# A change to a kernel

A Trainium2 kernel in Tile. Each change is traced through the code before it is run; then its result is given, and at the end why.

## The inputs

From the reference program:

~~~python
kernel_name = 'mk_seq_postln_d2_jaxref_r8_0ca6f2'
~~~

The reference program's inputs, by name, type and shape:

~~~text
L0_attn_x: float32 [8, 512, 128]
L0_attn_W_qkv: float32 [384, 128]
L0_attn_b_qkv: float32 [384]
L0_attn_W_out: float32 [128, 128]
L0_attn_b_out: float32 [128]
L0_ffn_w_gate: float32 [352, 128]
L0_ffn_w_up: float32 [352, 128]
L0_ffn_w_down: float32 [128, 352]
L1_attn_W_qkv: float32 [384, 128]
L1_attn_b_qkv: float32 [384]
L1_attn_W_proj: float32 [128, 128]
L1_attn_b_proj: float32 [128]
L1_ffn_wqkv: float32 [2, 128, 1536]
L1_ffn_q_scale: float32 [2, 64]
L1_ffn_k_scale: float32 [2, 64]
L1_ffn_wo: float32 [2, 512, 128]
L1_ffn_ln_g: float32 [2, 128]
L1_ffn_ln_b: float32 [2, 128]
L1_ffn_w1: float32 [2, 128, 682]
L1_ffn_b1: float32 [2, 682]
L1_ffn_w2: float32 [2, 341, 128]
L1_ffn_b2: float32 [2, 128]
~~~

## The kernel

This version passes the check below. Parts that the changes do not touch are left out, as marked.

~~~python
from contextlib import ExitStack
import numpy as np
import concourse.bass as bass
import concourse.tile as tile
from concourse import mybir
from concourse._compat import with_exitstack
F32 = mybir.dt.float32
F32R = mybir.dt.float32r
BF16 = mybir.dt.bfloat16
I32 = mybir.dt.int32
AF = mybir.ActivationFunctionType
ALU = mybir.AluOpType
AX = mybir.AxisListType
PSUM = bass.MemoryType.PSUM
P = 128
B, S, D = 8, 512, 128
NT = S // P
G = 4
LN_EPS = 1e-5
C_ID, C_TRI, C_SEL, C_MASK0, C_MASK, C_ROT = 0, 128, 256, 512, 640, 768
C_ALL = C_ROT + 4 * NT * 64
W_Q, W_K, W_V, W_O, W_ALL = 0, 128, 256, 384, 512
NI = 352
F_ALL = 2 * 3 * P + NI
I_CH = [(0, 128), (128, 128), (256, 96)]
HID = 341
H_CH = [(0, 128), (128, 128), (256, 85)]
HEADS, DH, INNER = 8, 64, 512
@with_exitstack
def body(ctx, tc, x, consts, rows, wa0, wa1, acols, bo, wf, wqkv, wo, w1, w2, cols, b2r, qs, ks, out):
    nc = tc.nc
    outer = ctx.enter_context(tc.tile_pool(name="outer", bufs=1))
    xn = outer.tile([P, B * NT, D], F32, name="xn")
    xs = outer.tile([P, B * NT, D], F32, name="xs")
    cst = outer.tile([P, C_ROT], F32, name="cst")
    acol = outer.tile([P, 2, 4], F32, name="acol")
    rowq = outer.tile([16, S], F32R, name="rowq")
    rowk = outer.tile([17, S], F32R, name="rowk")
    sel = outer.tile([P, 2 * P], BF16, name="sel")
    tri = outer.tile([P, P], BF16, name="tri")
    wa = [outer.tile([P, W_ALL], F32, name=f"wa{i}") for i in range(2)]
    wqkv_s = outer.tile([P, 2, 3 * INNER], F32, name="wqkv_s")
    wo_s = outer.tile([P, 2, 4, D], F32, name="wo_s")
    w1_s = outer.tile([P, 2, 2 * HID], F32, name="w1_s")
    w2_s = outer.tile([P, 2, 3, D], F32, name="w2_s")
    cols_s = outer.tile([P, 2, 8], F32, name="cols_s")
    stats = outer.tile([P, B * NT, 2], F32, name="stats")
# ... lines 48 to 52 left out
    half = outer.tile([P, NT], F32, name="half")
    nc.vector.memset(half, -0.5)
    ident = cst[:, C_ID : C_ID + P]
    nc.vector.tensor_copy(sel, cst[:, C_SEL : C_SEL + 2 * P])
    nc.vector.tensor_copy(tri, cst[:, C_TRI : C_TRI + P])
    with tc.tile_pool(name="rw", bufs=1) as once:
        raw = once.tile([17, 2, S], F32, name="raw")
# ... lines 60 to 62 left out
    held = lambda **k: tc.keep_in_program_order(nc.sync.dma_start(**k))
    def load_late():
        for b in range(1, B):
            held(out=xn[:, b * NT : (b + 1) * NT, :], in_=xv[:, b])
        held(out=cst[:, C_MASK0:C_ROT], in_=consts[:, C_MASK0:C_ROT])
        held(out=wa[1], in_=wa1)
        held(out=wqkv_s, in_=wqkv.rearrange("l p f -> p l f"))
        held(out=wo_s, in_=wo.rearrange("l (c p) d -> p l c d", p=P))
        held(out=w1_s, in_=w1.rearrange("l p f -> p l f"))
        held(out=w2_s, in_=w2.rearrange("l (c p) d -> p l c d", p=P))
        held(out=cols_s, in_=cols)
    def add_and_stats(pool, ps, base, b, c0, n):
        i0 = b * NT + c0
        nc.vector.tensor_tensor(xs[:, i0 : i0 + n, :], ps, base[:, i0 : i0 + n, :], ALU.add)
        bn = pool.tile([P, n, 6], F32, tag="bn", name="bn", bufs=2)
        for c in range(n):
            nc.vector.bn_stats(bn[:, c, :], xs[:, i0 + c, :])
        for c in range(n):
            nc.vector.bn_aggr(stats[:, i0 + c, :], bn[:, c, :])
    def layernorm(pool, b, on_act=False):
        r = pool.tile([P, NT], F32, tag="rstd", name="rstd", bufs=2)
        nc.gpsimd.tensor_scalar_add(r, stats[:, b * NT : (b + 1) * NT, 1], LN_EPS)
        nc.gpsimd.tensor_tensor(r, r, half, ALU.pow)
        if on_act:
            m = pool.tile([P, NT], F32, tag="mr", name="mr", bufs=2)
            nc.gpsimd.tensor_tensor(m, stats[:, b * NT : (b + 1) * NT, 0], r, ALU.mult)
            nc.gpsimd.tensor_scalar_mul(m, m, -1.0)
            for c in range(NT):
                i = b * NT + c
                nc.scalar.activation(xn[:, i, :], xs[:, i, :], AF.Identity, bias=m[:, c : c + 1], scale=r[:, c : c + 1])
            return
        for c in range(NT):
            i = b * NT + c
            nc.gpsimd.tensor_scalar(
                xn[:, i, :], xs[:, i, :], stats[:, i, 0:1], r[:, c : c + 1], ALU.subtract, ALU.mult
            )
    def attention(li, alibi, qs_, ks_, late=None):
        w, col = wa[li], acol[:, li]
        mm = lambda *a, **k: tc.keep_in_program_order(nc.tensor.matmul(*a, **k))
        tr = lambda *a, **k: tc.keep_in_program_order(nc.tensor.transpose(*a, **k))
        with ExitStack() as st:
            pool = lambda name, bufs, **k: st.enter_context(tc.tile_pool(name=f"{name}{li}", bufs=bufs, **k))
            const, work = pool("ac", 1), pool("aw", 2)
            dram = pool("ad", 2, space=bass.MemoryType.DRAM)
            p_s, p_t, p_av = pool("as", 3, space=PSUM), pool("at", 4, space=PSUM), pool("aav", 1, space=PSUM)
            bank = lambda name: p_t.tile([P, S], F32, tag="t", name=name)
            bvb = const.tile([P, P], F32, name="bvb")
            nc.vector.tensor_copy(bvb, col[:, 3:4].broadcast_to([P, P]))
            crow = const.tile([P, P], F32, name="crow")
            nc.scalar.dma_start(out=crow, in_=bo[li].partition_broadcast(P))
            qb = const.tile([P, 1], F32, name="qb")
            nc.vector.tensor_tensor(qb, col[:, 0:1], col[:, 1:2], ALU.mult)
            va = []
            for i in range(2):
                v = const.tile([P, NT, 16, 32], F32, name=f"va{i}")
                nc.gpsimd.memset(v, 0.0)
                nc.gpsimd.memset(v[:, :, :, 8:9], 1.0)
                va.append(v)
            def begin_x(b, h):
                ps = bank("xt_ps")
                for c in range(NT):
                    tr(ps[:, c * P : (c + 1) * P], xn[:, b * NT + c, :], ident)
                h["xT"] = work.tile([P, S], F32, tag="xT", name="xT", bufs=1)
                nc.vector.tensor_copy(h["xT"], ps)
            def begin_qk(b, h, n):
                ps = bank("qk_ps")
                mm(ps, lhsT=w[:, n * P : (n + 1) * P], rhs=h["xT"], start=True, stop=True)
                t = work.tile([P, S], F32, tag=f"x{n}", name="x", bufs=1)
                if n == 0:
                    nc.scalar.activation(t, ps, AF.Identity, bias=qb, scale=col[:, 0:1])
                else:
                    nc.scalar.activation(t, ps, AF.Identity, bias=col[:, 2:3])
                parts = work.tile([P, 2, S], F32R, tag=f"hl{n}", name="parts", bufs=1)
                hi, lo = parts[:, 0, :], parts[:, 1, :]
                nc.gpsimd.tensor_copy(hi, t)
                nc.gpsimd.tensor_tensor(lo, t, hi.bitcast(F32), ALU.subtract)
                far = dram.tile([2, 2, 64, S], F32R, tag=f"far{n}", name="far")
                for j in range(2):
                    nc.sync.dma_start(
                        out=far[j].bitcast(F32).rearrange("a c t -> c a t"), in_=parts[64 * j : 64 * j + 64].bitcast(F32)
                    )
                h["far", n] = far
            def load_qk(b, h, n, part):
                dst, pp = (qs_, ks_)[n][b % 2], slice(4 * part, 4 * part + 4)
                for j in range(2):
                    both = h["far", n][j].bitcast(F32).rearrange("a (p d) t -> a d p t", d=8)
                    for r in range(4):
                        at = 64 * j + 8 * r
                        nc.sync.dma_start(
                            out=dst[at : at + 8, pp].bitcast(F32), in_=both[r // 2 if n == 0 else r % 2][:, pp]
                        )
            def begin_v(b, h):
                h["o"] = work.tile([P, NT, P], F32, tag="o", name="o", bufs=3)
                ps = bank("v_ps").rearrange("p (c d) -> p c d", c=NT)
                for c in range(NT):
                    mm(ps[:, c, :], lhsT=h["xT"][:, c * P : (c + 1) * P], rhs=w[:, W_V : W_V + P], start=True, stop=True)
                nc.scalar.copy(va[b % 2][:, :, :, 0:8], ps.rearrange("p c (h d) -> p c h d", d=8))
            def with_bias(b):
                for c in range(NT):
                    nc.gpsimd.tensor_tensor(xs[:, b * NT + c, :], xn[:, b * NT + c, :], crow, ALU.add)
            def corrected(ps, lo, at, stop):
                for a in range(2):
                    for j in range(2):
                        r = slice(64 * j, 64 * j + 64)
                        mm(
                            ps[j][:, lo + 64 * a : lo + 64 * a + 64], lhsT=sel[r, a * P : (a + 1) * P],
                            rhs=tri[r, at : at + 64], start=False, stop=stop and a == 1, skip_group_check=True,
                        )
            def step(u, i, v, k):
                if u:
                    blk, pp = i // 2, i % 2
                    p, lo = 2 * u["g"] + pp, (i // 2) * P
                    q, kk = qs_[u["b"] % 2], ks_[u["b"] % 2]
                    ps = [p_s.tile([P, S], F32, tag="s", name="s_ps") for j in range(2)]
                    for j in range(2):
                        r = slice(64 * j, 64 * j + 63)
                        mm(
                            ps[j], lhsT=q[r, p, lo : lo + P], rhs=kk[r, p, :], start=True, stop=not alibi,
                            skip_group_check=True,
                        )
                if v:
                    vp, vlo = 2 * v["g"] + k % 2, (k // 2) * P
                    q, kk = qs_[v["b"] % 2], ks_[v["b"] % 2]
                    ts = [bank("t_ps") for j in range(2)]
                    for j in range(2):
                        r = slice(64 * j, 64 * j + 64)
                        mm(
                            ts[j], lhsT=kk[r, vp, vlo : vlo + P], rhs=q[r, vp, :], start=True, stop=not alibi,
                            skip_group_check=True,
                        )
                if u:
                    if alibi:
                        corrected(ps, lo, 0, True)
                    if i == 0:
                        u["m"] = work.tile([P, 2, 2, NT], F32, tag="m", name="m")
                    for j in range(2):
                        nc.vector.tensor_reduce(u["m"][:, j, pp, blk : blk + 1], ps[j], AX.X, ALU.max)
                if v:
                    if alibi:
                        corrected(ts, vlo, 64, True)
                    for j in range(2):
                        e = work.tile([P, S], F32, tag="e", name="e", bufs=13)
                        nc.scalar.activation(e, ts[j], AF.Exp, scale=float(SLOPES[2 * vp + j]) if alibi else 1.0)
                        v["e"].append(e)
            def shift(u):
                ps = bank("m_ps")[0:16, 0:P]
                tr(ps, u["m"].rearrange("p j a c -> p (j a c)"), ident)
                mt = work.tile([16, P], F32R, tag="mt", name="mt")
                nc.scalar.copy(mt, ps)
                q, g = qs_[u["b"] % 2], u["g"]
                for j in range(2):
                    at = 64 * j + 63
                    nc.gpsimd.dma_start(
                        out=q[at : at + 1, 2 * g : 2 * g + 2, :].bitcast(F32).rearrange("o a (c t) -> o (a c) t", t=P),
                        in_=mt[8 * j : 8 * j + 8, :].bitcast(F32),
                    )
            def values(u, blk):
                if blk == 0:
                    u["av"] = p_av.tile([P, S], F32, tag="av", name="av")
                for r in range(4):
                    mm(
                        u["av"][32 * r : 32 * r + 32, :], lhsT=va[u["b"] % 2][:, blk, 4 * u["g"] + r, :],
                        rhs=u["e"][4 * blk + r], start=(blk == 0), stop=(blk == NT - 1),
                    )
                if blk == NT - 1:
                    u["avs"] = work.tile([P, S], F32, tag="avs", name="avs")
                    nc.scalar.copy(u["avs"], u["av"])
            def divide(u):
# ... lines 231 to 233 left out
                den = work.tile([P, NT, 4], F32, tag="den", name="den")
                nc.vector.reciprocal(den, ps[:, :, :, 8])
                g = u["g"]
                nc.vector.tensor_tensor(
                    u["h"]["o"][:, :, g * 32 : (g + 1) * 32].rearrange("p c (r d) -> p c r d", d=8),
                    ps[:, :, :, 0:8],
                    den.unsqueeze(3).broadcast_to([P, NT, 4, 8]),
                    ALU.mult,
                )
                u["e"] = u["av"] = u["avs"] = None
            def end_o(h):
                ps = bank("ot_ps")
                for c in range(NT):
                    tr(ps[:, c * P : (c + 1) * P], h["o"][:, c, :], ident)
                h["oT"] = work.tile([P, S], F32, tag="oT", name="oT", bufs=1)
                nc.vector.tensor_copy(h["oT"], ps)
            def end_y(b, h):
                ps = bank("y_ps").rearrange("p (c d) -> p c d", c=NT)
                for c in range(NT):
                    mm(
                        ps[:, c, :], lhsT=h["oT"][:, c * P : (c + 1) * P], rhs=w[:, W_O : W_O + P], start=True, stop=True
                    )
                add_and_stats(work, ps, xs, b, 0, NT)
                layernorm(work, b)
            LAG, NU = 16, 2 * NT
            todo = {}
            later = lambda s, f, *a: todo.setdefault(s, []).append((f, a))
            batch, units = [{} for _ in range(B)], []
            for n in range(B * G):
                b, g = divmod(n, G)
                units.append({"b": b, "g": g, "h": batch[b], "e": []})
                s, z = n * NU, n * NU + LAG
                later(s + 9, shift, units[n])
                later(z + 12, divide, units[n])
                for blk in range(NT):
                    later(z + 2 * blk + 4, values, units[n], blk)
                if g == 0 and b + 1 < B:
                    early = max(s - 10, 1)
                    later(early, begin_x, b + 1, batch[b + 1])
                    later(early + 2, begin_qk, b + 1, batch[b + 1], 0)
                    later(early + 4, begin_qk, b + 1, batch[b + 1], 1)
                    for part in range(2):
                        for j in range(2):
                            later(s + 6 + 12 * part + 2 * j, load_qk, b + 1, batch[b + 1], j, part)
                    later(s + 20, begin_v, b + 1, batch[b + 1])
                    later(s + 20, with_bias, b + 1)
                if g == G - 1:
                    later(z + 15, end_o, batch[b])
                    later(z + 18, end_y, b, batch[b])
            begin_x(0, batch[0])
            begin_qk(0, batch[0], 0)
            begin_qk(0, batch[0], 1)
            for part in range(2):
                for j in range(2):
                    load_qk(0, batch[0], j, part)
            begin_v(0, batch[0])
            ps = bank("c_ps")[:, 0:P]
            mm(ps, lhsT=bvb, rhs=w[:, W_O : W_O + P], start=True, stop=True)
            nc.vector.tensor_tensor(crow, ps, crow, ALU.add)
            with_bias(0)
            if late:
                late()
            for s in range(B * G * NU + LAG + 20):
                n, i = divmod(s, NU)
                m, k = divmod(s - LAG, NU)
                step(units[n] if n < B * G else None, i, units[m] if 0 <= m < B * G else None, k)
                for f, a in todo.pop(s, []):
                    f(*a)
            assert not todo
    def ffn0():
        with ExitStack() as st:
            pool = lambda name, bufs, **k: st.enter_context(tc.tile_pool(name=f"f{name}", bufs=bufs, **k))
            const, work = pool("c", 1), pool("w", 2)
            p_g, p_t = pool("g", 2, space=PSUM), pool("t", 4, space=PSUM)
            def quantized(src, n, tag):
                nb = n // 16
                blocks = lambda t: t.rearrange("p (n k) -> p n k", k=16)
                over = lambda t: t.unsqueeze(2).broadcast_to([P, nb, 16])
                tile_ = lambda name, w: work.tile([P, w], F32, tag=f"{name}{tag}", name=name)
                sc, inv, y, m = tile_("sc", nb), tile_("inv", nb), tile_("y", n), tile_("m", n)
                nc.vector.tensor_reduce(sc, blocks(src), AX.X, ALU.max, apply_absolute_value=True)
                nc.vector.tensor_scalar(sc, sc, float(np.float32(1.0) / np.float32(6.0)), 1e-12, ALU.mult, ALU.max)
                nc.vector.reciprocal(inv, sc)
                nc.vector.tensor_scalar_mul(inv, inv, 1.0 - 2.0**-23)
                nc.gpsimd.tensor_tensor(blocks(y), blocks(src), over(inv), ALU.mult)
                nc.vector.tensor_single_scalar(m.bitcast(I32), y.bitcast(I32), 0x7F800000, ALU.bitwise_and)
                nc.vector.tensor_scalar(m, m, 1.0, 1.5 * 2.0**22, ALU.max, ALU.mult)
                nc.vector.tensor_tensor(y, y, m, ALU.add)
                nc.vector.tensor_tensor(y, y, m, ALU.subtract)
                nc.gpsimd.tensor_tensor(blocks(y), blocks(y), over(sc), ALU.mult)
                return y
            wgu = const.tile([P, 2, NI], F32, name="wgu")
            wd = const.tile([P, 3, D], F32, name="wd")
            wraw = const.tile([P, F_ALL], F32, name="wraw")
            nc.sync.dma_start(out=wraw, in_=wf)
            for j in range(2):
                wq = quantized(wraw[:, j * 3 * P : (j + 1) * 3 * P], 3 * P, "w")
                ps = p_t.tile([P, 3 * P], F32, tag="tr", name="w_ps")
                for c in range(3):
                    nc.tensor.transpose(ps[:, c * P : (c + 1) * P], wq[:, c * P : (c + 1) * P], ident)
                nc.scalar.copy(wgu[:, j, :], ps[:, 0:NI])
            wq = quantized(wraw[:, 6 * P : F_ALL], NI, "w")
            ps = p_t.tile([P, 3, P], F32, tag="tr", name="wd_ps")
            for c, (at, n) in enumerate(I_CH):
                nc.tensor.transpose(ps[0:n, c, :], wq[:, at : at + n], ident)
            for c, (at, n) in enumerate(I_CH):
                nc.scalar.copy(wd[0:n, c, :], ps[0:n, c, :])
            def begin(b):
                return quantized(xn[:, b * NT : (b + 1) * NT, :].rearrange("p c d -> p (c d)"), S, "x")
            def gated(b, xq):
                ps = p_t.tile([P, S], F32, tag="tr", name="xq_ps")
                for c in range(NT):
                    nc.tensor.transpose(ps[:, c * P : (c + 1) * P], xq[:, c * P : (c + 1) * P], ident)
                xqT = work.tile([P, S], F32, tag="xqT", name="xqT")
                nc.scalar.copy(xqT, ps)
                hq = []
                for half in range(2):
                    h = work.tile([P, 2, NI], F32, tag="h", name="h")
                    for t in range(2):
                        c = 2 * half + t
                        gp = p_g.tile([P, NI], F32, tag="g", name="gp")
                        up = p_g.tile([P, NI], F32, tag="u", name="up")
                        for j, ps in enumerate((gp, up)):
                            nc.tensor.matmul(
                                ps, lhsT=xqT[:, c * P : (c + 1) * P], rhs=wgu[:, j, :], start=True, stop=True
                            )
                        si = work.tile([P, NI], F32, tag="si", name="si")
                        nc.scalar.activation(si, gp, AF.Silu)
                        nc.vector.tensor_tensor(h[:, t, :], up, si, ALU.mult)
                    hq.append(quantized(h.rearrange("p t i -> p (t i)"), 2 * NI, "h"))
                return hq
            def down(b, hq):
                for half in range(2):
                    hT = work.tile([P, 3, 2, P], F32, tag="hT", name="hT")
                    for c, (at, n) in enumerate(I_CH):
                        ps = p_t.tile([P, 2, P], F32, tag="tr", name="hq_ps")
                        for t in range(2):
                            nc.tensor.transpose(ps[0:n, t, :], hq[half][:, t * NI + at : t * NI + at + n], ident)
                        nc.scalar.copy(hT[0:n, c], ps[0:n])
                    yp = p_t.tile([P, 2, D], F32, tag="tr", name="yp")
                    for t in range(2):
                        for c, (at, n) in enumerate(I_CH):
                            nc.tensor.matmul(
                                yp[:, t, :], lhsT=hT[0:n, c, t, :], rhs=wd[0:n, c, :], start=(c == 0), stop=(c == 2)
                            )
                    add_and_stats(work, yp, xn, b, 2 * half, 2)
                layernorm(work, b, on_act=True)
            xq = begin(0)
            before = None
            for b in range(B):
                hq = gated(b, xq)
                if b + 1 < B:
                    xq = begin(b + 1)
                if before:
                    down(*before)
                before = (b, hq)
            down(*before)
    def ffn1():
        mm = lambda *a, **k: tc.keep_in_program_order(nc.tensor.matmul(*a, **k))
        tr = lambda *a, **k: tc.keep_in_program_order(nc.tensor.transpose(*a, **k))
        act = lambda *a, **k: tc.keep_in_program_order(nc.scalar.activation(*a, **k))
        copy = lambda *a: tc.keep_in_program_order(nc.scalar.copy(*a))
        with ExitStack() as st:
            pool = lambda name, bufs, **k: st.enter_context(tc.tile_pool(name=f"l{name}", bufs=bufs, **k))
            const = pool("c", 1)
            p_qk, p_s, p_b = pool("q", 1, space=PSUM), pool("s", 1, space=PSUM), pool("b", 4, space=PSUM)
            bank = lambda name: p_b.tile([P, S], F32, tag="b", name=name)
            tiles = lambda t: t.rearrange("p (c d) -> p c d", c=NT)
            heads = lambda t: t.rearrange("p (h d) -> p h d", h=HEADS)
            PAD, K = 64, 2 * B
            tab = const.tile([P, 2, 2, 2, NT, DH], F32, name="tab")
            identb = const.tile([P, P], BF16, name="identb")
            nc.vector.tensor_copy(identb, ident)
            mask = const.tile([P, 2, 4, P], BF16, name="mask")
            for i, at in enumerate((C_MASK0, C_MASK)):
                nc.vector.tensor_copy(mask[:, i], cst[:, at : at + P].unsqueeze(1).broadcast_to([P, 4, P]))
            b2 = const.tile([P, 2, D], F32, name="b2")
            for l in range(2):
                nc.sync.dma_start(out=b2[:, l, :], in_=b2r[l].partition_broadcast(P))
            kTs = []
            for i in range(2):
                t = const.tile([P, 4, PAD + S], F32, name=f"kT{i}")
                nc.gpsimd.memset(t[:, :, 0:PAD], 0.0)
                kTs.append(t)
            with tc.tile_pool(name="lr", bufs=1) as once:
                rot = once.tile([P, 4, NT, DH], F32, name="rot")
                nc.sync.dma_start(out=rot.rearrange("p a c d -> p (a c d)"), in_=consts[:, C_ROT:C_ALL])
                sc = once.tile([P, 2, 2, DH], F32, name="sc")
# ... lines 422 to 447 left out
            def shifted(src, name):
                h = work.tile([P, NT, D], F32, tag=name, name=name, bufs=1)
                nc.gpsimd.memset(h[0:1, 0, 64:128], 0.0)
                for at, n in ((0, 112), (112, 15)):
                    nc.sync.dma_start(out=h[at + 1 : at + 1 + n, :, 64:128], in_=src[at : at + n, :, 64:128])
                nc.sync.dma_start(out=h[0:1, 1:NT, 64:128], in_=src[P - 1 : P, 0 : NT - 1, 64:128])
                nc.sync.dma_start(out=h[:, :, 0:64], in_=src[:, :, 0:64])
                return h
            def transposed(src, name, bufs):
                ps = bank(name)
                for c in range(NT):
                    tr(ps[:, c * P : (c + 1) * P], src[:, c, :], ident)
                t = work.tile([P, S], F32, tag=name, name=name, bufs=bufs)
                copy(t, ps)
                return t
            def rows_of(k):
                return slice((k % B) * NT, (k % B + 1) * NT)
            def proj(k, c, h):
                l = k // B
                if c == 0:
                    item[k]["ss"] = work.tile([P, NT, 2 * HEADS], F32, tag="ss", name="ss")
                ps = p_qk.tile([P, 2, INNER], F32, tag="qk", name="qk_ps")
# ... lines 470 to 474 left out
                sq = work.tile([P, 2 * INNER], F32, tag="sq", name="sq", bufs=1)
                act(sq, ps.rearrange("p n f -> p (n f)"), AF.Square)
                r = work.tile([P, 2, INNER], F32, tag="r", name="r", bufs=6)
                t2 = work.tile([P, 2, INNER], F32, tag="t2", name="t2")
# ... lines 479 to 495 left out
            def inverse_root(k):
                ss = item[k]["ss"].rearrange("p c h -> p (c h)")
                y, t = (work.tile([P, NT * 2 * HEADS], F32, tag=n, name=n) for n in ("nrm", "nt"))
                nc.vector.tensor_scalar_max(ss, ss, 1e-24)
                nc.vector.tensor_single_scalar(y.bitcast(I32), ss.bitcast(I32), 1, ALU.logical_shift_right)
                nc.vector.tensor_single_scalar(y.bitcast(I32), y.bitcast(I32), 0x7FFFFFFF, ALU.bitwise_xor)
                nc.vector.tensor_scalar_mul(y, y, 1.8352575e-20)
                for i in range(3):
                    nc.vector.scalar_tensor_tensor(t, ss, -0.5, y, ALU.mult, ALU.mult)
                    nc.vector.tensor_tensor(t, t, y, ALU.mult)
                    nc.vector.scalar_tensor_tensor(y, t, 1.5, y, ALU.add, ALU.mult)
                item[k]["nrm"] = y.rearrange("p (c n h) -> p c n h", c=NT, n=2)
            def k_norm(k, c, h):
                r = h["r"]
                nc.gpsimd.tensor_tensor(
                    heads(r[:, 1]), heads(r[:, 1]), item[k]["nrm"][:, c, 1, :].unsqueeze(2).broadcast_to([P, HEADS, DH]),
                    ALU.mult,
                )
            def operands(k, c, h):
                r = h.pop("r")
                h["qT"] = work.tile([P, 4, P], F32, tag="qT", name="qT")
                for n, dst in ((0, h["qT"]), (1, kTs[k % 2][:, :, PAD + c * P : PAD + (c + 1) * P])):
                    ps = tiles(bank("t_ps"))
                    for i in range(4):
                        tr(ps[:, i, :], r[:, n, i * P : (i + 1) * P], ident)
                    copy(dst, ps)
            def scores(k, c, h):
                kT, qT = kTs[k % 2], h.pop("qT")
                sp = [p_s.tile([P, 4, P], F32, tag=f"s{s}", name="sp") for s in range(2)]
# ... lines 525 to 535 left out
                m = work.tile([P, 2, 4], F32, tag="m", name="m")
# ... lines 537 to 541 left out
                pw = work.tile([P, 2, 4, P], F32, tag="pw", name="pw", bufs=3)
                den = work.tile([P, 2, 4], F32, tag="den", name="den")
# ... lines 544 to 555 left out
            def v_of(k, c, h):
# ... lines 557 to 561 left out
                v = work.tile([P, INNER], F32, tag="v", name="v", bufs=4)
                even = work.tile([P, INNER], F32, tag="ve", name="ve", bufs=4)
# ... lines 564 to 571 left out
            def weights_T(k, c, h):
                pw = h.pop("pw")
                h["pT"] = work.tile([P, 2, 4, P], F32, tag="pT", name="pT")
                for s in range(2):
                    ps = tiles(bank("p_ps"))
                    for pr in range(4):
                        tr(ps[:, pr, :], pw[:, s, pr, :], ident)
                    nc.vector.tensor_copy(h["pT"][:, s], ps)
            def values(k, c, h):
# ... lines 581 to 591 left out
                h["oT"] = work.tile([P, 4, P], F32, tag="oT", name="oT")
# ... lines 593 to 612 left out
            def normed(k):
                l, h = k // B, shifted(xs[:, rows_of(k), :], "hn")
                x = xs[:, rows_of(k), :]
                st_ = work.tile([P, NT, 2], F32, tag="st", name="st")
                bn = work.tile([P, NT, 6], F32, tag="bnh", name="bnh")
# ... lines 618 to 621 left out
                r = work.tile([P, NT], F32, tag="rh", name="rh")
# ... lines 623 to 632 left out
            def normed_T(k):
                item[k]["nT"] = transposed(item[k].pop("hn"), "nT", 1)
            def geglu(k):
                l, nT = k // B, item[k]["nT"]
                u = work.tile([P, 3, S], F32, tag="u", name="u", bufs=2)
                for c, (at, n) in enumerate(H_CH):
                    gp, ap = bank("gp"), bank("ap")
                    for ps, o in ((gp, HID), (ap, 0)):
                        mm(ps[0:n], lhsT=w1_s[:, l, o + at : o + at + n], rhs=nT, start=True, stop=True)
                    act(u[0:n, c, :], gp[0:n], AF.Gelu, bias=cols_s[0:n, l, 3 + c : 4 + c])
                    nc.vector.scalar_tensor_tensor(
                        u[0:n, c, :], ap[0:n], cols_s[0:n, l, c : c + 1], u[0:n, c, :], ALU.add, ALU.mult
                    )
                item[k]["u"] = u
            def finished(b):
                bn = work.tile([P, NT, 6], F32, tag="bnf", name="bnf")
                for c in range(NT):
                    nc.vector.bn_stats(bn[:, c, :], xs[:, b * NT + c, :])
                for c in range(NT):
                    nc.vector.bn_aggr(stats[:, b * NT + c, :], bn[:, c, :])
                layernorm(work, b)
                nc.sync.dma_start(out=ov[:, b], in_=xn[:, b * NT : (b + 1) * NT, :])
            ov = out.rearrange("b (c p) d -> p b c d", p=P)
            def load(k):
                item[k]["h"] = shifted((xs if k >= B else xn)[:, rows_of(k), :], "hq")
            def load_T(k):
                item[k]["hT"] = transposed(item[k].pop("h"), "hT", 3)
            LAST = NT * K
            def at_(j, f):
                if 0 <= j < LAST:
                    f(*divmod(j, NT), chunk[j])
            load(0)
            load_T(0)
            for t in range(LAST + 15):
# ... lines 667 to 672 left out
                at_(t, proj)
                if c == 1 and 0 <= k - 3 < K:
                    normed_T(k - 3)
                if c == 2 and 0 <= k - 3 < K:
                    geglu(k - 3)
                if c == 3 and k + 1 < K:
                    load_T(k + 1)
                at_(t - 5, scores)
                sums(t - 8, t - 15)
                at_(t - 7, values)
                if c == 3 and 0 <= k - 2 < K:
                    normed(k - 2)
    with tc.tile_pool(name="ops", bufs=1) as ops:
        qs_, ks_ = ([ops.tile([P, 8, S], F32R, name=f"{n}{i}") for i in range(2)] for n in "qk")
        for i in range(2):
            nc.vector.memset(qs_[i].bitcast(F32), 0.0)
            nc.gpsimd.memset(ks_[i].bitcast(F32), 0.0)
        def constant_rows(i, start):
            for j in range(2):
                for t, at, src in ((ks_[i], 63, rowk[16:17]), (qs_[i], 32, rowq), (ks_[i], 32, rowk[0:16])):
                    n = src.shape[0]
                    start(
                        out=t[64 * j + at : 64 * j + at + n].bitcast(F32),
                        in_=src.bitcast(F32).unsqueeze(1).broadcast_to([n, 8, S]),
                    )
        def first_late():
            constant_rows(1, held)
            load_late()
        constant_rows(0, nc.sync.dma_start)
        attention(0, True, qs_, ks_, first_late)
        for i in range(2):
            for j in range(2):
                nc.gpsimd.memset(ks_[i][64 * j + 32 : 64 * j + 48].bitcast(F32), 0.0)
        ffn0()
        attention(1, False, qs_, ks_)
    ffn1()
SLOPES = np.power(np.float32(2.0), np.float32(8.0) * np.arange(0, -16, -1, dtype=np.float32) / np.float32(16)).astype(
    np.float32
)
def _constants():
    p, f = np.arange(P)[:, None], np.arange(P)[None, :]
    c = np.zeros((P, C_ALL), np.float32)
    c[:, C_ID : C_ID + P] = p == f
    i = p % 64
# ... lines 717 to 722 left out
    c[:, C_MASK0 : C_MASK0 + P] = np.where(seen & ((p >= 64) | (f >= 64)), 0.0, -1e30)
    half = np.arange(0, DH, 2, dtype=np.float32)
    inv_freq = np.float32(1.0) / np.float32(10000.0) ** (half / np.float32(DH))
    t = np.arange(S, dtype=np.float32)
    freqs = (t[:, None] * inv_freq[None, :]).astype(np.float64)
    base = (half + np.float32(0.4 * DH)) / np.float32(1.4 * DH)
    power = (t - S // 2) / np.float32(32.0)
    scale = base.astype(np.float64)[None, :] ** power.astype(np.float64)[:, None]
    cos, sin = np.cos(freqs), np.sin(freqs)
    for n, sc in enumerate((8.0 * scale, 1.0 / scale)):
        for k, (a, z) in enumerate(((cos, cos), (-sin, sin))):
            tab = np.concatenate([a * sc, z * sc], 1).reshape(NT, P, DH).transpose(1, 0, 2)
            at = C_ROT + (2 * n + k) * NT * DH
            c[:, at : at + NT * DH] = tab.reshape(P, NT * DH)
    at, blk = np.arange(S) - S // 2, np.arange(S) // 64
# ... lines 738 to 744 left out
def _attention_layout(w_qkv, b_qkv, w_out):
    order = np.arange(P).reshape(8, 2, 8).transpose(1, 0, 2).reshape(-1)
    w = np.zeros((P, W_ALL), np.float32)
    w[:, W_Q : W_Q + P] = w_qkv[0:P][order].T
    w[:, W_K : W_K + P] = w_qkv[P : 2 * P][order].T
    w[:, W_V : W_V + P] = w_qkv[2 * P :].T
    w[:, W_O : W_O + P] = w_out.T
    c = np.zeros((P, 4), np.float32)
    c[:, 1], c[:, 2], c[:, 3] = b_qkv[0:P][order], b_qkv[P : 2 * P][order], b_qkv[2 * P :]
    return w, c, order // 8
def kernel(**inputs):
# ... lines 756 to 759 left out
    wa, acols = [], []
# ... lines 761 to 765 left out
    wf = np.zeros((P, F_ALL), np.float32)
    for n, name in enumerate(("L0_ffn_w_gate", "L0_ffn_w_up")):
        for c, (at, rows) in enumerate(I_CH):
# ... lines 769 to 774 left out
        for c, (at, n) in enumerate(H_CH):
# ... lines 776 to 786 left out
    args = [nc.dram_tensor(k, v.shape, mybir.dt.from_np(v.dtype), kind="ExternalInput").ap() for k, v in given.items()]
    args.append(nc.dram_tensor("out", (B, S, D), F32, kind="ExternalOutput").ap())
# ... lines 789 to 793 left out
~~~

## The check

Each version is built for the chip and then run in the instruction-level simulator with its race detector on. The run must end, and the outputs must be finite and agree with the reference within bounds. A version can fail by a data race, a semaphore race, a deadlock, NaN or inf, wrong values, a read of memory that it has not written, or a refusal by the build. The simulator fills memory that was never written with NaN and refuses most reads of bytes that still belong to an earlier tile. Tile gives a tile its slot at its first write; tiles of one tag take their slots in the order in which the code first writes them, while other ready work may be reordered; a deadlock over slots is found when the kernel is built.

## Change 1, to the kernel above

~~~diff
--- before.py
+++ after.py
@@ -96,7 +96,83 @@
             nc.gpsimd.tensor_scalar(
                 xn[:, i, :], xs[:, i, :], stats[:, i, 0:1], r[:, c : c + 1], ALU.subtract, ALU.mult
             )
-    def attention(li, alibi, qs_, ks_, late=None):
+    def quantized(src, n, y, m, dst, small):
+        nb = n // 16
+        blocks = lambda t: t.rearrange("p (n k) -> p n k", k=16)
+        over = lambda t: t.unsqueeze(2).broadcast_to([P, nb, 16])
+        sc, inv = (small.tile([P, 2 * NI // 16], F32, tag=t, name=t, bufs=n_)[:, 0:nb] for t, n_ in (("sc", 2), ("inv", 1)))
+        nc.vector.tensor_reduce(sc, blocks(src), AX.X, ALU.max, apply_absolute_value=True)
+        nc.vector.tensor_scalar(sc, sc, float(np.float32(1.0) / np.float32(6.0)), 1e-12, ALU.mult, ALU.max)
+        nc.vector.reciprocal(inv, sc)
+        nc.vector.tensor_scalar_mul(inv, inv, 1.0 - 2.0**-23)
+        nc.gpsimd.tensor_tensor(blocks(y), blocks(src), over(inv), ALU.mult)
+        nc.scalar.activation(m, y, AF.Abs)
+        nc.vector.tensor_scalar(m, m, 1.5, 2.0**22, ALU.max, ALU.mult)
+        nc.vector.tensor_tensor(y, y, m, ALU.add)
+        nc.vector.tensor_tensor(y, y, m, ALU.subtract)
+        nc.gpsimd.tensor_tensor(blocks(dst), blocks(y), over(sc), ALU.mult)
+    def tokens(b):
+        return xs[:, b * NT : (b + 1) * NT, :].rearrange("p c d -> p (c d)")
+    def quantize_tokens(b, y, m, small):
+        quantized(xn[:, b * NT : (b + 1) * NT, :].rearrange("p c d -> p (c d)"), S, y, m, tokens(b), small)
+    def quantize_weights(piece, small, bank):
+        for j in range(3):
+            n = 3 * P if j < 2 else NI
+            raw, y, m = piece(), piece(), piece()
+            nc.sync.dma_start(out=raw[:, 0:n], in_=wf[:, 3 * P * j : 3 * P * j + n])
+            quantized(raw[:, 0:n], n, y[:, 0:n], m[:, 0:n], y[:, 0:n], small)
+            ps = bank("w_ps")
+            if j < 2:
+                for c in range(3):
+                    nc.tensor.transpose(ps[:, c * P : (c + 1) * P], y[:, c * P : (c + 1) * P], ident)
+                nc.scalar.copy(wgu[:, j, :], ps[:, 0:NI])
+            else:
+                for c, (at, n) in enumerate(I_CH):
+                    nc.tensor.transpose(ps[0:n, c * P : (c + 1) * P], y[:, at : at + n], ident)
+                for c, (at, n) in enumerate(I_CH):
+                    nc.scalar.copy(wd[0:n, c, :], ps[0:n, c * P : (c + 1) * P])
+    def operand_steps(li, qs_, ks_, va, mm, tr, bank, work, dram, qb):
+        w, col = wa[li], acol[:, li]
+        def begin_x(b, h):
+            ps = bank("xt_ps")
+            for c in range(NT):
+                tr(ps[:, c * P : (c + 1) * P], xn[:, b * NT + c, :], ident)
+            h["xT"] = work.tile([P, S], F32, tag="xT", name="xT", bufs=1)
+            nc.vector.tensor_copy(h["xT"], ps)
+        def begin_qk(b, h, n):
+            ps = bank("qk_ps")
+            mm(ps, lhsT=w[:, n * P : (n + 1) * P], rhs=h["xT"], start=True, stop=True)
+            t = work.tile([P, S], F32, tag=f"x{n}", name="x", bufs=1)
+            if n == 0:
+                nc.scalar.activation(t, ps, AF.Identity, bias=qb, scale=col[:, 0:1])
+            else:
+                nc.scalar.activation(t, ps, AF.Identity, bias=col[:, 2:3])
+            parts = work.tile([P, 2, S], F32R, tag=f"hl{n}", name="parts", bufs=1)
+            hi, lo = parts[:, 0, :], parts[:, 1, :]
+            nc.gpsimd.tensor_copy(hi, t)
+            nc.gpsimd.tensor_tensor(lo, t, hi.bitcast(F32), ALU.subtract)
+            far = dram.tile([2, 2, 64, S], F32R, tag=f"far{n}", name="far")
+            for j in range(2):
+                nc.sync.dma_start(
+                    out=far[j].bitcast(F32).rearrange("a c t -> c a t"), in_=parts[64 * j : 64 * j + 64].bitcast(F32)
+                )
+            h["far", n] = far
+        def load_qk(b, h, n, part):
+            dst, pp = (qs_, ks_)[n][b % 2], slice(4 * part, 4 * part + 4)
+            for j in range(2):
+                both = h["far", n][j].bitcast(F32).rearrange("a (p d) t -> a d p t", d=8)
+                for r in range(4):
+                    at = 64 * j + 8 * r
+                    nc.sync.dma_start(
+                        out=dst[at : at + 8, pp].bitcast(F32), in_=both[r // 2 if n == 0 else r % 2][:, pp]
+                    )
+        def begin_v(b, h):
+            ps = bank("v_ps").rearrange("p (c d) -> p c d", c=NT)
+            for c in range(NT):
+                mm(ps[:, c, :], lhsT=h["xT"][:, c * P : (c + 1) * P], rhs=w[:, W_V : W_V + P], start=True, stop=True)
+            nc.scalar.copy(va[b % 2][:, :, :, 0:8], ps.rearrange("p c (h d) -> p c h d", d=8))
+        return begin_x, begin_qk, load_qk, begin_v
+    def attention(li, alibi, qs_, ks_, va, batch, late=None, tail=None):
         w, col = wa[li], acol[:, li]
         mm = lambda *a, **k: tc.keep_in_program_order(nc.tensor.matmul(*a, **k))
         tr = lambda *a, **k: tc.keep_in_program_order(nc.tensor.transpose(*a, **k))
@@ -110,53 +186,11 @@
             nc.vector.tensor_copy(bvb, col[:, 3:4].broadcast_to([P, P]))
             crow = const.tile([P, P], F32, name="crow")
             nc.scalar.dma_start(out=crow, in_=bo[li].partition_broadcast(P))
-            qb = const.tile([P, 1], F32, name="qb")
-            nc.vector.tensor_tensor(qb, col[:, 0:1], col[:, 1:2], ALU.mult)
-            va = []
-            for i in range(2):
-                v = const.tile([P, NT, 16, 32], F32, name=f"va{i}")
-                nc.gpsimd.memset(v, 0.0)
-                nc.gpsimd.memset(v[:, :, :, 8:9], 1.0)
-                va.append(v)
-            def begin_x(b, h):
-                ps = bank("xt_ps")
-                for c in range(NT):
-                    tr(ps[:, c * P : (c + 1) * P], xn[:, b * NT + c, :], ident)
-                h["xT"] = work.tile([P, S], F32, tag="xT", name="xT", bufs=1)
-                nc.vector.tensor_copy(h["xT"], ps)
-            def begin_qk(b, h, n):
-                ps = bank("qk_ps")
-                mm(ps, lhsT=w[:, n * P : (n + 1) * P], rhs=h["xT"], start=True, stop=True)
-                t = work.tile([P, S], F32, tag=f"x{n}", name="x", bufs=1)
-                if n == 0:
-                    nc.scalar.activation(t, ps, AF.Identity, bias=qb, scale=col[:, 0:1])
-                else:
-                    nc.scalar.activation(t, ps, AF.Identity, bias=col[:, 2:3])
-                parts = work.tile([P, 2, S], F32R, tag=f"hl{n}", name="parts", bufs=1)
-                hi, lo = parts[:, 0, :], parts[:, 1, :]
-                nc.gpsimd.tensor_copy(hi, t)
-                nc.gpsimd.tensor_tensor(lo, t, hi.bitcast(F32), ALU.subtract)
-                far = dram.tile([2, 2, 64, S], F32R, tag=f"far{n}", name="far")
-                for j in range(2):
-                    nc.sync.dma_start(
-                        out=far[j].bitcast(F32).rearrange("a c t -> c a t"), in_=parts[64 * j : 64 * j + 64].bitcast(F32)
-                    )
-                h["far", n] = far
-            def load_qk(b, h, n, part):
-                dst, pp = (qs_, ks_)[n][b % 2], slice(4 * part, 4 * part + 4)
-                for j in range(2):
-                    both = h["far", n][j].bitcast(F32).rearrange("a (p d) t -> a d p t", d=8)
-                    for r in range(4):
-                        at = 64 * j + 8 * r
-                        nc.sync.dma_start(
-                            out=dst[at : at + 8, pp].bitcast(F32), in_=both[r // 2 if n == 0 else r % 2][:, pp]
-                        )
-            def begin_v(b, h):
+            begin_x, begin_qk, load_qk, begin_v = operand_steps(li, qs_, ks_, va, mm, tr, bank, work, dram, qb[:, li : li + 1])
+            begun = len(batch)
+            batch += [{} for _ in range(B - begun)]
+            def hold_o(h):
                 h["o"] = work.tile([P, NT, P], F32, tag="o", name="o", bufs=3)
-                ps = bank("v_ps").rearrange("p (c d) -> p c d", c=NT)
-                for c in range(NT):
-                    mm(ps[:, c, :], lhsT=h["xT"][:, c * P : (c + 1) * P], rhs=w[:, W_V : W_V + P], start=True, stop=True)
-                nc.scalar.copy(va[b % 2][:, :, :, 0:8], ps.rearrange("p c (h d) -> p c h d", d=8))
             def with_bias(b):
                 for c in range(NT):
                     nc.gpsimd.tensor_tensor(xs[:, b * NT + c, :], xn[:, b * NT + c, :], crow, ALU.add)
@@ -258,7 +292,7 @@
             LAG, NU = 16, 2 * NT
             todo = {}
             later = lambda s, f, *a: todo.setdefault(s, []).append((f, a))
-            batch, units = [{} for _ in range(B)], []
+            units = []
             for n in range(B * G):
                 b, g = divmod(n, G)
                 units.append({"b": b, "g": g, "h": batch[b], "e": []})
@@ -267,7 +301,7 @@
                 later(z + 12, divide, units[n])
                 for blk in range(NT):
                     later(z + 2 * blk + 4, values, units[n], blk)
-                if g == 0 and b + 1 < B:
+                if g == 0 and begun <= b + 1 < B:
                     early = max(s - 10, 1)
                     later(early, begin_x, b + 1, batch[b + 1])
                     later(early + 2, begin_qk, b + 1, batch[b + 1], 0)
@@ -277,70 +311,47 @@
                             later(s + 6 + 12 * part + 2 * j, load_qk, b + 1, batch[b + 1], j, part)
                     later(s + 20, begin_v, b + 1, batch[b + 1])
                     later(s + 20, with_bias, b + 1)
+                if g == 0:
+                    later(s + 20 if b else s, hold_o, batch[b])
                 if g == G - 1:
                     later(z + 15, end_o, batch[b])
                     later(z + 18, end_y, b, batch[b])
-            begin_x(0, batch[0])
-            begin_qk(0, batch[0], 0)
-            begin_qk(0, batch[0], 1)
-            for part in range(2):
-                for j in range(2):
-                    load_qk(0, batch[0], j, part)
-            begin_v(0, batch[0])
+            if not begun:
+                begin_x(0, batch[0])
+                begin_qk(0, batch[0], 0)
+                begin_qk(0, batch[0], 1)
+                for part in range(2):
+                    for j in range(2):
+                        load_qk(0, batch[0], j, part)
+                begin_v(0, batch[0])
             ps = bank("c_ps")[:, 0:P]
             mm(ps, lhsT=bvb, rhs=w[:, W_O : W_O + P], start=True, stop=True)
             nc.vector.tensor_tensor(crow, ps, crow, ALU.add)
-            with_bias(0)
+            for b in range(max(begun, 1)):
+                with_bias(b)
             if late:
-                late()
+                late(lambda: work.tile([P, S], F32, tag="e", name="e", bufs=13), work, bank)
             for s in range(B * G * NU + LAG + 20):
                 n, i = divmod(s, NU)
                 m, k = divmod(s - LAG, NU)
                 step(units[n] if n < B * G else None, i, units[m] if 0 <= m < B * G else None, k)
                 for f, a in todo.pop(s, []):
                     f(*a)
+                if tail and s >= B * G * NU and (s - B * G * NU) % 3 == 0:
+                    t = (s - B * G * NU) // 3
+                    tail(t, *(work.tile([P, 2, S], F32R, tag=f"hl{t % 2}", name="parts", bufs=1)[:, i, :].bitcast(F32) for i in range(2)), work)
             assert not todo
-    def ffn0():
+    def ffn0(qs_, ks_, va, batch):
         with ExitStack() as st:
             pool = lambda name, bufs, **k: st.enter_context(tc.tile_pool(name=f"f{name}", bufs=bufs, **k))
-            const, work = pool("c", 1), pool("w", 2)
+            work, dram = pool("w", 2), pool("d", 2, space=bass.MemoryType.DRAM)
             p_g, p_t = pool("g", 2, space=PSUM), pool("t", 4, space=PSUM)
-            def quantized(src, n, tag):
-                nb = n // 16
-                blocks = lambda t: t.rearrange("p (n k) -> p n k", k=16)
-                over = lambda t: t.unsqueeze(2).broadcast_to([P, nb, 16])
-                tile_ = lambda name, w: work.tile([P, w], F32, tag=f"{name}{tag}", name=name)
-                sc, inv, y, m = tile_("sc", nb), tile_("inv", nb), tile_("y", n), tile_("m", n)
-                nc.vector.tensor_reduce(sc, blocks(src), AX.X, ALU.max, apply_absolute_value=True)
-                nc.vector.tensor_scalar(sc, sc, float(np.float32(1.0) / np.float32(6.0)), 1e-12, ALU.mult, ALU.max)
-                nc.vector.reciprocal(inv, sc)
-                nc.vector.tensor_scalar_mul(inv, inv, 1.0 - 2.0**-23)
-                nc.gpsimd.tensor_tensor(blocks(y), blocks(src), over(inv), ALU.mult)
-                nc.vector.tensor_single_scalar(m.bitcast(I32), y.bitcast(I32), 0x7F800000, ALU.bitwise_and)
-                nc.vector.tensor_scalar(m, m, 1.0, 1.5 * 2.0**22, ALU.max, ALU.mult)
-                nc.vector.tensor_tensor(y, y, m, ALU.add)
-                nc.vector.tensor_tensor(y, y, m, ALU.subtract)
-                nc.gpsimd.tensor_tensor(blocks(y), blocks(y), over(sc), ALU.mult)
-                return y
-            wgu = const.tile([P, 2, NI], F32, name="wgu")
-            wd = const.tile([P, 3, D], F32, name="wd")
-            wraw = const.tile([P, F_ALL], F32, name="wraw")
-            nc.sync.dma_start(out=wraw, in_=wf)
-            for j in range(2):
-                wq = quantized(wraw[:, j * 3 * P : (j + 1) * 3 * P], 3 * P, "w")
-                ps = p_t.tile([P, 3 * P], F32, tag="tr", name="w_ps")
-                for c in range(3):
-                    nc.tensor.transpose(ps[:, c * P : (c + 1) * P], wq[:, c * P : (c + 1) * P], ident)
-                nc.scalar.copy(wgu[:, j, :], ps[:, 0:NI])
-            wq = quantized(wraw[:, 6 * P : F_ALL], NI, "w")
-            ps = p_t.tile([P, 3, P], F32, tag="tr", name="wd_ps")
-            for c, (at, n) in enumerate(I_CH):
-                nc.tensor.transpose(ps[0:n, c, :], wq[:, at : at + n], ident)
-            for c, (at, n) in enumerate(I_CH):
-                nc.scalar.copy(wd[0:n, c, :], ps[0:n, c, :])
-            def begin(b):
-                return quantized(xn[:, b * NT : (b + 1) * NT, :].rearrange("p c d -> p (c d)"), S, "x")
-            def gated(b, xq):
+            mm, tr = nc.tensor.matmul, nc.tensor.transpose
+            bank = lambda name: p_t.tile([P, S], F32, tag="tr", name=name)
+            begin_x, begin_qk, load_qk, begin_v = operand_steps(1, qs_, ks_, va, mm, tr, bank, work, dram, qb[:, 1:2])
+            temps = lambda n: (work.tile([P, n], F32, tag=f"{t}{n}", name=t) for t in "ym")
+            def gated(b):
+                xq = tokens(b)
                 ps = p_t.tile([P, S], F32, tag="tr", name="xq_ps")
                 for c in range(NT):
                     nc.tensor.transpose(ps[:, c * P : (c + 1) * P], xq[:, c * P : (c + 1) * P], ident)
@@ -360,7 +371,10 @@
                         si = work.tile([P, NI], F32, tag="si", name="si")
                         nc.scalar.activation(si, gp, AF.Silu)
                         nc.vector.tensor_tensor(h[:, t, :], up, si, ALU.mult)
-                    hq.append(quantized(h.rearrange("p t i -> p (t i)"), 2 * NI, "h"))
+                    h = h.rearrange("p t i -> p (t i)")
+                    y, m = temps(2 * NI)
+                    quantized(h, 2 * NI, y, m, y, work)
+                    hq.append(y)
                 return hq
             def down(b, hq):
                 for half in range(2):
@@ -378,15 +392,24 @@
                             )
                     add_and_stats(work, yp, xn, b, 2 * half, 2)
                 layernorm(work, b, on_act=True)
-            xq = begin(0)
+            y, m = temps(S)
+            quantize_tokens(B - 1, y, m, work)
             before = None
             for b in range(B):
-                hq = gated(b, xq)
-                if b + 1 < B:
-                    xq = begin(b + 1)
+                hq = gated(b)
                 if before:
                     down(*before)
                 before = (b, hq)
+                if b in (3, 5):
+                    n, h = len(batch), {}
+                    batch.append(h)
+                    begin_x(n, h)
+                    begin_qk(n, h, 0)
+                    begin_qk(n, h, 1)
+                    for part in range(2):
+                        for j in range(2):
+                            load_qk(n, h, j, part)
+                    begin_v(n, h)
             down(*before)
     def ffn1():
         mm = lambda *a, **k: tc.keep_in_program_order(nc.tensor.matmul(*a, **k))
@@ -695,16 +718,31 @@
                         out=t[64 * j + at : 64 * j + at + n].bitcast(F32),
                         in_=src.bitcast(F32).unsqueeze(1).broadcast_to([n, 8, S]),
                     )
-        def first_late():
+        va = []
+        for i in range(2):
+            v = ops.tile([P, NT, 16, 32], F32, name=f"va{i}")
+            nc.gpsimd.memset(v, 0.0)
+            nc.gpsimd.memset(v[:, :, :, 8:9], 1.0)
+            va.append(v)
+        wgu = ops.tile([P, 2, NI], F32, name="wgu")
+        wd = ops.tile([P, 3, D], F32, name="wd")
+        qb = ops.tile([P, 2], F32, name="qb")
+        nc.vector.tensor_tensor(qb, acol[:, :, 0], acol[:, :, 1], ALU.mult)
+        def first_late(piece, small, bank):
             constant_rows(1, held)
+            quantize_weights(piece, small, bank)
             load_late()
+        def first_tail(t, y, m, small):
+            if t < B - 1:
+                quantize_tokens(t, y, m, small)
+        second = []
         constant_rows(0, nc.sync.dma_start)
-        attention(0, True, qs_, ks_, first_late)
+        attention(0, True, qs_, ks_, va, [], first_late, first_tail)
         for i in range(2):
             for j in range(2):
                 nc.gpsimd.memset(ks_[i][64 * j + 32 : 64 * j + 48].bitcast(F32), 0.0)
-        ffn0()
-        attention(1, False, qs_, ks_)
+        ffn0(qs_, ks_, va, second)
+        attention(1, False, qs_, ks_, va, second)
     ffn1()
 SLOPES = np.power(np.float32(2.0), np.float32(8.0) * np.arange(0, -16, -1, dtype=np.float32) / np.float32(16)).astype(
     np.float32
~~~

### Trace

1. Hunks in order.
- H1: `quantized` moves to body level with caller-given `y`, `m`, `dst`; tags "sc" (bufs=2) and "inv" (bufs=1). The `bitwise_and` with 0x7F800000 becomes `AF.Abs` on ScalarE, and the constants (1.0, 1.5·2^22) become (1.5, 2^22). New `quantize_tokens` writes into `xs`; `quantize_weights` uses tag "e" pieces and `bank`. `operand_steps` is added.
- H2: `qb`, `va` and the begin steps leave `attention`; `hold_o` allocates tag "o" (bufs=3).
- H3/H4: `batch` is passed in; begin steps are gated by `begun`.
- H5: `hold_o` is scheduled, `with_bias` runs for begun batches, `late` gets pieces, `tail` uses tags "hl0"/"hl1". `ffn0` loses `const`, gains a DRAM pool and `operand_steps(1, ...)`.
- H5 to H7: `gated` reads `tokens(b)`; batch 7 is quantized first; operands of layer 1 begin at b=3 and b=5.
- H8: `va`, `wgu`, `wd`, `qb` move to pool `ops`; new calls.

2. Does the new rounding equal the old one? After scaling, |y| lies in [0, 6). Old: m = max(2^e, 1)·1.5·2^22, with 2^e the binade of |y|. For |y|<2, m = 1.5·2^22, in [2^22, 2^23), ulp 0.5. For [2,4), m = 1.5·2^23, ulp 1. For [4,6), m = 1.5·2^24, ulp 2. Each m is a multiple of its step, so (y+m)−m rounds y to the grid 0, 0.5, 1, 1.5, 2, 3, 4, 6.
New: m = max(|y|, 1.5)·2^22. For |y|≤1.5, m = 1.5·2^22, unchanged. For |y| in (1.5,2), m lies in (1.5·2^22, 2^23): a 24-bit mantissa times a power of two, so ulp 0.5 and m is a multiple of 0.5. For [2,4), m is in [2^23, 2^24), ulp 1; for [4,6), in [2^24, 1.5·2^24), ulp 2. So m is still a multiple of the step, and y+m rounds on the same grid.

3. Where can they differ? Binade edges: a negative y with |y| within about 2^-22 relative of 2 or 4 pulls y+m into the lower binade. Example y=−2: m=2^23, sum 2^23−2 exact, result −2. With |y| = 2+k·2^-22, m = 2^23+k, and the sum is under 2^23 only for k≤2; it then rounds to −2, the right value. A positive y just under 2 crosses upward and gives 2 or a neighbour, on a handful of bit patterns. Ties: the old m gives ties to even on a fixed parity; the new parity follows the last bit of |y|. An exact tie such as y=2.5 or 5 has last bit 0, m even, so the behaviour holds. The Trainium skill page "ScalarE: Activation LUTs" lists abs with a budget of 1 ULP and in every table set; an m off by one ulp is still a multiple of the step. The arithmetic agrees but for isolated patterns.

4. Tag "e" in `quantize_weights`: bufs=13, each j takes three pieces, all released after the transposes (`y`) or last reads (`m`, `raw`). Widths 384, 384, 352 fit in S=512. Only `[:, 0:n]` is written and read. For j=2, transposes write `ps[0:n, c*P:...]` and copies read the same ranges, n=128,128,96. The PE transposes are not held in program order but depend only on the weights chain; the four "t" slots are taken in write order and each earlier holder (`xt_ps`, `qk_ps`, `v_ps`, `c_ps`) frees without them. `raw` loads by an unheld DMA on sync. No slot cycle appears.

5. Tag "o". Old allocation was in `begin_v` of b+1 at s+20; the new `tile()` call for batch b is at 32b+20 (0 for b=0). First read of `u["h"]["o"]`: `divide` of unit g=0 at z+12 = s+28. 20<28, so the key exists. The slot comes at the first write, which is still `divide`.

6. The tail in layer 0. Loop runs to s=163; tail fires at s=128+3t, t=0..11, quantizing for t≤6 at s=128..146. It reads `xn` of batch t after `end_y(t)`. `end_y(b)`: n=4b+3, z=32b+24+16, z+18 = 32b+58. b=0..2: 58, 90, 122, before 128. b=3: 154, and B=8 gives B·G·NU = 8·4·8 = 256, not 128. Correction: the loop runs to s=291, tail fires at 256+3t, t=0..11. `end_y(6)` is at 250 <274 (t=6), and `end_y(0..5)` earlier still; `end_y(7)` at 282, and batch 7 is left to `ffn0`. After `layernorm`, `xs` of those batches is dead, so `tokens(t)` may overwrite it.

7. The tail's tiles. The generator `work.tile(..., tag=f"hl{t % 2}", bufs=1)[:, i, :] for i in range(2)` calls `tile()` once per i. So `y` and `m` are two different tiles of one tag, "hl0" for t=0, with `bufs=1`: one slot of [P, 2, S]. Is the lifetime disjoint? `nc.gpsimd.tensor_tensor(blocks(y), blocks(src), over(inv), ALU.mult)` first writes `y`, which takes the slot. `nc.scalar.activation(m, y, AF.Abs)` is the first write of `m` and needs the same slot. `y` is released only after all its accessors, including that activation, `tensor_tensor(y, y, m, ALU.add)` and the final GpSimd multiply. The activation waits for the slot; the slot waits for the activation. Both tiles are live in one instruction, so no schedule resolves this. It occurs at t=0, s=256, and is a slot deadlock found at build. For t=7..11 tiles are made and never touched; that comes later.

8. `ffn0`: `gated(b)` reads `tokens(b)`, then `add_and_stats(work, yp, xn, ...)` overwrites `xs` of b after the transposes; Tile orders that. At b=3 `down(0..2)` are done, so `begin_x(0)` sees the normalized `xn`; at b=5 batch 1 likewise. Tags "y704" bufs=2: `hq` of b holds two tiles until `down(b)`, issued after `gated(b+1)`; the old tag "yh" had this pattern, and `down(b)` needs "tr" and "hT" only; of these `gated(b+1)` takes only "tr", which it releases before its quantize. `xqT` has two slots, "h" two. The begin steps add tags xT, x0, x1, hl0, hl1 (14 KiB per partition), while `wraw`, the "w" temporaries leave; `va` (16 KiB) and `wgu`, `wd` (4.3 KiB) are now live throughout `ops`. In attention the growth is about 4.6 KiB; the total depends on left-out lines, so it is not formed.

9. Layer 1: `begun`=2, begins run for b+1≥2, `with_bias(0)` and `(1)` run up front; `xs` is rewritten from `xn`. `load_qk` writes rows 64j+0..31, the memset rows 32..47, ahead of them. `qb` reads `acol`, loaded in left-out lines 48 to 52.

10. Weighing: the arithmetic holds (steps 2–3); space is uncertain but grows little. The certain fault is step 7: `y` and `m` share a single-slot tag while one instruction reads one and writes the other. The forecast is a slot deadlock reported when the kernel is built; a space refusal is a lesser alternative.

Verdict before the run: it deadlocks (chance of passing: 3 in 100).

### Result

The version deadlocked.

~~~text
DeadlockException: Deadlock detected!
Tile sc_7586 (needed by I-7588, InstTensorReduce from kernel.py::104) is waiting for a slot of tag 'sc' (without tag= or offset=, a tile's tag is its name) of pool 'aw0' (bufs=2); all of that tag's slots are held by sc_7457, sc_7519.
Tile parts_7456 (needed by I-7464, InstActivation from kernel.py::109) is waiting for a slot of tag 'hl0' of pool 'aw0' (bufs=1); all of that tag's slots are held by parts_7455.
Tile parts_7518 (needed by I-7526, InstActivation from kernel.py::109) is waiting for a slot of tag 'hl1' of pool 'aw0' (bufs=1); all of that tag's slots are held by parts_7517.
If the tiles on a line above must be live at the same time, raise bufs= for their tag or give some of them another tag.
  line 827, in kernel: with tile.TileContext(nc) as tc:
~~~

## Trying a fix

Step 7 found this fault: parts_7455 is `y` and parts_7456 is `m` at t=0; parts_7517 and parts_7518 repeat it on "hl1". The stalled calls keep sc_7457 and sc_7519, so sc_7586 waits too. A repair must make one tile per call and pass its halves.

~~~diff
--- before.py
+++ after.py
@@ -340,5 +340,7 @@
                 if tail and s >= B * G * NU and (s - B * G * NU) % 3 == 0:
                     t = (s - B * G * NU) // 3
-                    tail(t, *(work.tile([P, 2, S], F32R, tag=f"hl{t % 2}", name="parts", bufs=1)[:, i, :].bitcast(F32) for i in range(2)), work)
+                    if t < B - 1:
+                        parts = work.tile([P, 2, S], F32R, tag=f"hl{t % 2}", name="parts", bufs=1)
+                        tail(t, parts[:, 0, :].bitcast(F32), parts[:, 1, :].bitcast(F32), work)
             assert not todo
     def ffn0(qs_, ks_, va, batch):
~~~

Each call now holds one slot, whose halves hold `y` and `m`; t=2 takes "hl0" after t=0's last GpSimd multiply, and no cycle remains. The guard also leaves out the untouched tiles of t=7 to 11. No bytes are added. Printed tiles of `outer`, `ops` and attention come to about 212,700 of about 212,800 bytes per partition, so left-out tiles could overflow it. A hidden ordering or value fault in `ffn0` is the other risk. Chance of passing: 84 in 100.

The patched version passed the check.

The run confirms that one tile per call removes the cycle and that the space risk did not come true; the patched version was not run on a chip. The "must" above is too strict: the message also allows more `bufs` or another tag, where the space suffices. The patch cures the fault and keeps the interleaved quantization of batches 0 to 6. The guard drops only tiles that `first_tail` left untouched, and no run tested it alone. The total of about 212,700 bytes and its limit are sums by hand that no run prints.

## Why change 1 failed

The rule is Tile's: a tile takes its slot at its first write and holds it until its last access, so two tiles of a tag used by one instruction need two slots. The message gives the same advice.

Before the change the temporaries had tags of their own for `y` and `m`, with two slots each. `begin_qk` uses "hl0" and "hl1" safely, because `hi` and `lo` are halves of one `parts` tile.

On a chip. The build stops while the instructions are being ordered, so no program exists and nothing reaches a chip.

The trace in hindsight. Step 7 decided it, with the cause that the message names and the run of the patched version bears out. Step 6 first used 128 for B·G·NU and corrected it to 256 in place. Step 4's "depend only on the weights chain" is loose, since the transposes also read `ident` and need a "t" slot. Step 8's "about 4.6 KiB" is low: 4352 bytes for `wgu` and `wd` plus three slots of 192 bytes for "sc" and "inv" come to about 4.8 KiB. The patched version keeps the new rounding, the pools and their `bufs`, so its pass settles the doubt over space, and shows that the arithmetic of steps 2 and 3 stays within the check's bounds on its inputs. Step 8's "needs "tr" and "hT" only" leaves out the tags "bn", "rstd" and "mr" of `down`, which `gated` does not use. Step 9's load of `acol` rested on left-out lines.

To carry over. When a refactor passes temporaries into a helper through a generator or comprehension, count how many times `tile()` runs under each tag, and compare the number of those tiles that must be live at the same time with `bufs`. An instruction that reads one and writes another needs both live.
